# A change to a kernel

A Trainium2 kernel in raw Bass. Each change is traced through the code before it is run; then its result is given, and at the end why.

## The inputs

From the reference program:

~~~python
kernel_name = 'mk_seq_preln_d2_jaxref_r8_d3afc8'
~~~

The reference program's inputs, by name, type and shape:

~~~text
L0_attn_x: float32 [8, 512, 128]
L0_attn_wq: float32 [128, 16, 64]
L0_attn_bq: float32 [16, 64]
L0_attn_wk: float32 [128, 16, 64]
L0_attn_bk: float32 [16, 64]
L0_attn_wv: float32 [128, 16, 64]
L0_attn_bv: float32 [16, 64]
L0_attn_wo: float32 [16, 64, 128]
L0_attn_bo: float32 [128]
L0_ffn_w_gate: float32 [352, 128]
L0_ffn_w_up: float32 [352, 128]
L0_ffn_w_down: float32 [128, 352]
L1_attn_Wq: float32 [128, 16, 8]
L1_attn_Wk: float32 [128, 16, 8]
L1_attn_Wv: float32 [128, 16, 8]
L1_attn_Wout: float32 [16, 8, 128]
L1_ffn_norm_w: float32 [128]
L1_ffn_w1: float32 [512, 128]
L1_ffn_w3: float32 [512, 128]
L1_ffn_w2: float32 [128, 512]
L1_ffn_gate_w: float32 [8, 128]
L1_ffn_a1: float32 [8, 16, 128]
L1_ffn_b1: float32 [8, 512, 16]
L1_ffn_a3: float32 [8, 16, 128]
L1_ffn_b3: float32 [8, 512, 16]
L1_ffn_a2: float32 [8, 16, 512]
L1_ffn_b2: float32 [8, 128, 16]
~~~

## The kernel

This version passes the check below. Parts that the changes do not touch are left out, as marked.

~~~python
from contextlib import ExitStack
import numpy as np
import concourse.bass as bass
# ... lines 4 to 9 stand in the diff
AX = mybir.AxisListType
P = 128
NB, S, D = 8, 512, 128
NT = S // P
HD = 1024
NC0 = HD // P
EPS_LN, EPS_ATT, EPS_RMS = 1e-5, 1e-6, 1e-6
I0 = 352
QB = 16
KT0 = [(0, 128), (128, 128), (256, 96)]
H1, DH = 16, 8
F1, E1, R1 = 512, 8, 16
NF = F1 // P
# ... lines 23 to 27 left out
class Steps:
    def __init__(self, eng, sem, i=0, per=0):
        self.eng, self.sem, self.base, self.n, self.per = eng, sem, (i * per if per else 0), 0, per
    def step(self, ins):
        ins.then_inc(self.sem, 1)
        self.n += 1
        return self.base + self.n
    def wait(self, value=None):
        self.eng.wait_ge(self.sem, self.base + self.n if value is None else value)
# ... lines 37 to 41 left out
def wait_apart(eng, turns, sem, value):
    eng.wait_ge(sem, value)
    eng.sem_inc(turns, 1)
LAST = NB - 1
RING = 4
RING_BANKS = (1, 2, 3, 7)
def is_seq(i, b):
    return isinstance(i, int) and i == b
def wait_if(eng, sem, value):
    if not isinstance(value, int) or value > 0:
        eng.wait_ge(sem, value)
# ... lines 53 to 58 left out
def seq(i):
    return bass.ds(i * S, S)
def tile_of(buf, i, t):
    return buf[:, bass.ds(i * NT + t, 1), :].rearrange("p a d -> p (a d)")
def statistics(nc, g, dve, ch, src, k=0):
    for t in range(NT):
        ch.step(nc.vector.bn_stats(g.st[:, k, t, :], src(t)))
    wait_apart(dve, g.turns_v, ch.sem, ch.base + ch.n)
# ... lines 67 to 70 left out
def apply_norm(nc, g, dve, ch, src, dst, ready, skip=0, k=0):
    dve.wait_ge(g.factor_ready, ready)
    for t in range(NT):
        ch.step(nc.vector.tensor_scalar(dst(t), src(t)[:, skip:D], g.mv[:, k, t, 0:1], g.factor[:, k, t:t + 1], ALU.subtract, ALU.mult))
    ch.wait()
def norm_factor(nc, g, pool, ch, ready, rms=False, k=0):
    wait_apart(pool, g.turns_g, g.stats_ready, ready)
    ch.link(nc.gpsimd.tensor_scalar(g.vare[:], g.mv[:, k, :, 1], EPS_LN, 1.0, ALU.add, ALU.mult))
# ... lines 79 to 82 left out
    ch.link(nc.gpsimd.tensor_tensor(g.vare[:], g.fac1[:], g.fac1[:], ALU.mult))
    ch.link(nc.gpsimd.tensor_tensor(g.vare[:], g.vare[:], g.mv[:, k, :, 1], ALU.mult))
    wait_apart(pool, g.turns_g, ch.sem, ch.base + ch.n)
    ch.link(nc.gpsimd.tensor_scalar(g.vare[:], g.vare[:], EPS_RMS, 1.0, ALU.add, ALU.mult))
    ch.link(nc.gpsimd.tensor_tensor(g.vare[:], g.vare[:], g.mhalf[:], ALU.pow))
    nc.gpsimd.tensor_tensor(g.factor[:, k, :], g.fac1[:], g.vare[:], ALU.mult).then_inc(g.factor_ready, 1)
# ... lines 89 to 110 left out
def attention0(nc, g, w):
    X, XN, xs, xT, PRE, ident = g.X, g.XN, g.xs, g.xT, g.PRE, g.ident
    with ExitStack() as ctx:
        def sb(name, shape, dt=F32):
            return ctx.enter_context(nc.sbuf_tensor(name, shape, dt))
        def sem(name):
            return ctx.enter_context(nc.semaphore(name))
        PS = g.PS
# ... lines 119 to 132 left out
        x0_loaded, x_loaded, w_loaded = sem("x0_loaded"), sem("x_loaded"), sem("a_w_loaded")
        consts, w_ready, dve_setup = sem("a_consts"), sem("a_w_ready"), sem("a_dve_setup")
        dve_norm, normed, staged = sem("a_dve_norm"), sem("a_normed"), sem("a_staged")
        turned, xT_ready, kq_ready, e_ready = sem("a_turned"), sem("a_xT_ready"), sem("a_kq_ready"), sem("a_e_ready")
        elu_ready = sem("a_elu_ready")
        kq_done, g_ready, g_read, ks_ready = sem("a_kq_done"), sem("a_g_ready"), sem("a_g_read"), sem("a_ks_ready")
        kv_steps, av_ready, aw_ready = sem("a_kv_steps"), sem("a_av_ready"), sem("a_aw_ready")
        ln_ready, z_ready, ratio_ready = sem("a_ln_ready"), sem("a_z_ready"), sem("a_ratio_ready")
        out_ready, out_kept = sem("a_out_ready"), sem("a_out_kept")
        w_steps, w_quantised, padded = sem("a_w_steps"), sem("a_w_quantised"), sem("a_padded")
# ... lines 143 to 147 left out
        def _(sp):
# ... lines 149 to 155 left out
            for dst, src in loads:
                sp.dma_start(dst, src).then_inc(w_loaded, 16)
# ... lines 158 to 161 left out
            for dst, src in g.later_loads:
                sp.dma_start(dst, src).then_inc(g.later_loaded, 16)
# ... lines 164 to 166 left out
        def _(pe):
            def turn_x(i):
                pe.wait_ge(staged, i * 16 + 16)
                wait_if(pe, xT_ready, i)
# ... lines 171 to 173 left out
            def k_or_q(i, u):
                if u == 0:
                    pe.wait_ge(xT_ready, i + 1)
                wait_if(pe, kq_done, i * 16 + u + 1 - RING)
                bank = PS[:, RING_BANKS[u % RING], :]
# ... lines 179 to 193 left out
            def output(i, slot, chunks):
# ... lines 195 to 201 left out
                if chunks[-1] == NC0 - 1:
                    ins.then_inc(out_ready, 1)
# ... lines 204 to 222 left out
        def _(act):
            def keep_x(i):
                act.wait_ge(turned, i + 1)
                nc.scalar.activation(xT[:, :], PS[:, 0, :], ACT.Copy).then_inc(xT_ready, 1)
            def log(i, slot, c):
                if c == 0:
                    act.wait_ge(ks_ready, i + 1)
                nc.scalar.activation(Qs[:, slot, c, :], Qs[:, slot, c, :], ACT.Ln, bias=eps_c[:, 0:1], scale=ks[:, c:c + 1]).then_inc(ln_ready, 1)
            def quotient(i, slot, c):
                act.wait_ge(ln_ready, i * NC0 + c + 2)
                nc.scalar.activation(Qs[:, slot, c:c + 2, :], Qs[:, slot, c:c + 2, :], ACT.Exp, bias=lneps[:, 0:1], scale=-1.0).then_inc(z_ready, 1)
# ... lines 234 to 253 left out
        def _(pool):
# ... lines 255 to 258 left out
            def weigh(i):
                pool.wait_ge(av_ready, i + 1)
                wait_if(pool, out_ready, i)
                nc.gpsimd.tensor_tensor(AW[:, :, :], WO[:, :, :], av[:, :].unsqueeze(2).broadcast_to([P, NC0, D]), ALU.mult).then_inc(aw_ready, 1)
            def ratio(i, slot, c):
                wait_apart(pool, g.turns_g, z_ready, i * 4 + c // 2 + 1)
                nc.gpsimd.tensor_scalar(Qs[:, slot, c:c + 2, :], Qs[:, slot, c:c + 2, :], -1.0, 1.0, ALU.mult, ALU.add).then_inc(ratio_ready, 1)
# ... lines 266 to 282 left out
            for r in (2, 5, 8):
                nc.gpsimd.memset(g.ffn_w[:, r, :], 0.0).then_inc(padded, 1)
# ... lines 285 to 290 left out
        def _(dve):
# ... lines 292 to 299 left out
            def key_sums(i):
# ... lines 301 to 304 left out
                nc.vector.tensor_tensor(GV[:, :, :], gps, WVT[:, :, :], ALU.mult).then_inc(g_read, 1)
# ... lines 306 to 313 left out
                nc.vector.tensor_tensor(av[:, :], kv[:, :], rk[:, :], ALU.mult).then_inc(av_ready, 1)
            def keep_output(i):
                dve.wait_ge(out_ready, i + 1)
                nc.vector.tensor_copy(PRE[:, seq(i)], PS[:, 6, :]).then_inc(out_kept, 1)
# ... lines 318 to 345 left out
            nc.vector.tensor_tensor(WK[:], WK[:], wk_row[:], ALU.subtract).then_inc(dve_setup, 1)
            nc.vector.tensor_tensor(WQ[:], WQ[:], wq_row[:], ALU.subtract).then_inc(dve_setup, 1)
# ... lines 348 to 351 left out
            nc.vector.tensor_tensor(WVT[:, :, :], WVT[:, :, :], rk[:, :].unsqueeze(2).broadcast_to([P, NC0, P]), ALU.subtract).then_inc(dve_setup, 1)
# ... lines 353 to 365 left out
class Projection:
    def __init__(self, nc, g, sb, sem):
# ... lines 368 to 372 left out
        self.xT, self.qkf, self.rem = (g.PRE[:, 2 * k * S:2 * (k + 1) * S].rearrange("p (m s) -> p m s", m=2) for k in range(3))
        self.qk_rows = nc.dram_tensor("qk_rows", [2, 2, 2, 51, NPAIR * S], BF16, kind="Internal").ap()
        (self.staged, self.turned, self.xT_ready, self.q_ready, self.k_ready, self.qf_ready, self.kf_ready, self.part1,
         self.part2, self.rem1, self.part3, self.parts_out, self.s_ready, self.max_ready) = (sem("p_" + n) for n in (
             "staged", "turned", "xT_ready", "q_ready", "k_ready", "qf_ready", "kf_ready", "part1", "part2", "rem1",
             "part3", "parts_out", "s_ready", "max_ready"))
        self.rows_in = [sem("p_rows_in%d" % h) for h in range(NHALF)]
# ... lines 380 to 391 left out
    def rows(self, sp, n, slot, h):
# ... lines 393 to 396 left out
        for par in range(2):
            own, heads = slice(64 * par, 64 * par + 51), slice(4 * h, 4 * h + 4)
            for m, dst in enumerate((self.qS[own, slot, heads, :], self.kS[own, slot, heads, :])):
                src = self.qk_rows[slot, m, par].rearrange("r (a s) -> r a s", a=NPAIR)[:, heads, :]
                sp.dma_start(dst, src).then_inc(self.rows_in[h], 16)
# ... lines 402 to 406 left out
    def project(self, pe, i, slot, weight, done):
        pe.wait_ge(self.xT_ready, i + 1)
        self.nc.tensor.matmul(self.g.PS[:, 0, :], weight[:, :], self.xT[:, slot, :], start=True, stop=True).then_inc(done, 1)
    def keep_x(self, act, i, slot):
        act.wait_ge(self.turned, i + 1)
        self.nc.scalar.activation(self.xT[:, slot, :], self.g.PS[:, 0, :], ACT.Copy).then_inc(self.xT_ready, 1)
    def keep(self, act, i, m, done, kept):
# ... lines 414 to 416 left out
        self.nc.scalar.activation(self.qkf[:, m, :], self.g.PS[:, 0, :], ACT.Copy, scale=(DH ** -0.5 if m == 0 else 1.0)).then_inc(kept, 1)
        act.wait_ge(kept, i + 1)
        self.nc.scalar.activation(self.parts[:, m, 0, :], self.qkf[:, m, :], ACT.Copy).then_inc(self.part1, 1)
    def second_part(self, act, i, m):
        act.wait_ge(self.rem1, i * 2 + m + 1)
        self.nc.scalar.activation(self.parts[:, m, 1, :], self.rem[:, m, :], ACT.Copy).then_inc(self.part2, 1)
    def first_rest(self, pool, i, m):
        pool.wait_ge(self.part1, i * 2 + m + 1)
        self.nc.gpsimd.tensor_tensor(self.rem[:, m, :], self.qkf[:, m, :], self.parts[:, m, 0, :], ALU.subtract).then_inc(self.rem1, 1)
    def third_part(self, pool, i, m):
        pool.wait_ge(self.part2, i * 2 + m + 1)
        self.nc.gpsimd.tensor_tensor(self.parts[:, m, 2, :], self.rem[:, m, :], self.parts[:, m, 1, :], ALU.subtract).then_inc(self.part3, 1)
def ffn0(nc, g):
    X, XN, PRE, ident, PS, pr = g.X, g.XN, g.PRE, g.ident, g.PS, g.projection
    with ExitStack() as ctx:
        def sb(name, shape, dt=F32):
            return ctx.enter_context(nc.sbuf_tensor(name, shape, dt))
        def sem(name):
            return ctx.enter_context(nc.semaphore("b_" + name))
# ... lines 436 to 443 left out
        (gelu_ready, staged, turned, att_added, xq_ready, xq_turned, xqT_ready, gate_ready, silu_ready, h_made, hq_ready,
         hq_turned, hqT_ready, down_ready, down_added, xq_steps, h_steps, final_steps, w_turned, w_kept,
         h_rounded, up_ready, rescale_steps, cleared, cleared2, fixed_out, xn_ready, x_rounded, tail_steps,
         out_normed) = (sem(n) for n in (
# ... lines 448 to 458 left out
        def _(sp):
            def stage(i):
                if not is_seq(i, 0):
                    sp.wait_ge(turned, i)
                sp.dma_start(gs[:, :], PRE[:, seq(i)]).then_inc(staged, 16)
# ... lines 464 to 469 left out
            for slot in range(2):
                for m in range(2):
                    for par in range(2):
                        sp.dma_start(pr.qk_rows[slot, m, par, 48:51, :].rearrange("r (a s) -> r a s", a=NPAIR),
                                     pr.fixed[:, m, :].unsqueeze(1).broadcast_to([3, NPAIR, S])).then_inc(fixed_out, 16)
# ... lines 475 to 484 left out
        def _(pe):
# ... lines 486 to 497 left out
            def gate_up(i, half):
                if half == 0:
                    pe.wait_ge(xqT_ready, i + 1)
                if not (half == 0 and is_seq(i, 0)):
                    pe.wait_ge(h_made, i * 2 + half)
# ... lines 503 to 507 left out
            def down(i, half):
                pe.wait_ge(hq_ready, i * 2 + half + 1)
                if not (half == 0 and is_seq(i, 0)):
                    pe.wait_ge(hqT_ready, (i * 2 + half) * 2)
# ... lines 512 to 515 left out
                pe.wait_ge(hqT_ready, (i * 2 + half) * 2 + 2)
# ... lines 517 to 560 left out
        def _(act):
            def keep_xq(i):
                act.wait_ge(xq_turned, i + 1)
                nc.scalar.activation(xqT[:, :], PS[:, 0, :], ACT.Copy).then_inc(xqT_ready, 1)
            def silu(i, half):
                act.wait_ge(gate_ready, i * 2 + half + 1)
                if not (half == 0 and is_seq(i, 0)):
                    act.wait_ge(h_made, i * 2 + half)
                nc.scalar.activation(sg[:, :, :], PS[:, 2:4, 0:I0], ACT.Silu).then_inc(silu_ready, 1)
            def keep_h(i, half):
                act.wait_ge(hq_turned, i * 2 + half + 1)
                if not (half == 0 and is_seq(i, 0)):
                    act.wait_ge(down_ready, i * 2 + half)
                nc.scalar.activation(hqT[:, :, 0:2, :], PS[:, 6:8, 0:2 * P].rearrange("p b (r n) -> p b r n", r=2), ACT.Copy).then_inc(hqT_ready, 1)
                nc.scalar.activation(hqT[0:96, :, 2, :], PS[0:96, 6:8, 2 * P:3 * P], ACT.Copy).then_inc(hqT_ready, 1)
# ... lines 576 to 608 left out
            for part in (slice(0, S), slice(S, NB * S)):
                nc.scalar.activation(PRE[:, part], PRE[:, part], ACT.Gelu_apprx_tanh, bias=g.bo_c[:, 0:1]).then_inc(gelu_ready, 1)
            nc.scalar.preload_act_table_set("silu_and_others")
            act.wait_ge(w_turned, 2)
            nc.scalar.activation(g.wgT[:, :], PS[:, 2, 0:I0], ACT.Copy).then_inc(w_kept, 1)
            nc.scalar.activation(g.wuT[:, :], PS[:, 3, 0:I0], ACT.Copy).then_inc(w_kept, 1)
            nc.scalar.activation(g.wdT[:, 0:2, :], PS[:, 4, 0:2 * P].rearrange("p (r n) -> p r n", r=2), ACT.Copy).then_inc(w_kept, 1)
            nc.scalar.activation(g.wdT[0:96, 2, :], PS[0:96, 4, 2 * P:3 * P], ACT.Copy).then_inc(w_kept, 1)
# ... lines 617 to 624 left out
        def _(pool):
            def factor(n, k):
# ... lines 627 to 632 left out
                wait_apart(pool, g.turns_g, ch.sem, ch.base + ch.n)
                nc.gpsimd.tensor_scalar(shift[:, k, :], shift[:, k, :], -1.0, 1.0, ALU.mult, ALU.mult).then_inc(g.factor_ready, 1)
# ... lines 635 to 640 left out
            def rescale_h(i, half):
                pool.wait_ge(h_rounded, i * 2 + half + 1)
                ch = Steps(pool, rescale_steps, i * 2 + half, 1)
                rescale(nc.gpsimd, ch, hh[:, half, :, :].rearrange("p j (b k) -> p (j b) k", k=QB), q_h[half]).then_inc(hq_ready, 1)
# ... lines 645 to 674 left out
        def _(dve):
            def whole(i):
                return X[:, bass.ds(i * NT, NT), :].rearrange("p a d -> p (a d)")
            def add_att(i):
                dve.wait_ge(turned, i + 1)
                nc.vector.tensor_tensor(whole(i), whole(i), PS[:, 0, :], ALU.add).then_inc(att_added, 1)
# ... lines 681 to 693 left out
            def make_h(i, half):
                dve.wait_ge(up_ready, i * 2 + half + 1)
                dve.wait_ge(silu_ready, i * 2 + half + 1)
                if not is_seq(i, 0):
                    dve.wait_ge(hq_turned, i * 2 + half - 1)
                nc.vector.tensor_tensor(hh[:, half, :, :], sg[:, :, :], PS[:, 4:6, 0:I0], ALU.mult).then_inc(h_made, 1)
            def quantise_h(i, half):
                dve.wait_ge(h_made, i * 2 + half + 1)
                if not is_seq(i, 0):
                    dve.wait_ge(hq_ready, i * 2 + half - 1)
                ch = Steps(dve, h_steps, i * 2 + half, QSTEPS)
                quantise(nc, ch, hh[:, half, :, :].rearrange("p j (b k) -> p (j b) k", k=QB), q_h[half]).then_inc(h_rounded, 1)
                ch.end()
            def add_down(i):
                dve.wait_ge(down_ready, i * 2 + 2)
                nc.vector.tensor_tensor(whole(i), whole(i), PS[:, 1, :], ALU.add).then_inc(down_added, 1)
# ... lines 710 to 744 left out
def ring(n, last=False):
    return (n if last else n + (n >= 14) + (n >= 34)) % 3
def attention1(nc, g):
    X, XN, xs, ident, PS = g.X, g.XN, g.xs, g.ident, g.PS
    with ExitStack() as ctx:
        def sb(name, shape, dt=F32):
            return ctx.enter_context(nc.sbuf_tensor(name, shape, dt))
        def sem(name):
            return ctx.enter_context(nc.semaphore("c_" + name))
        OTs, onT = g.PRE[:, 6 * S:7 * S], g.PRE[:, 7 * S:8 * S]
        halves = sb("halves", [P, 4, P], BF16)
# ... lines 756 to 764 left out
        qS, kS, xT = pr.qS, pr.kS, pr.xT
        turned, xT_ready, q_ready, k_ready, qf_ready, kf_ready, rows_in, s_ready, max_ready = (
            pr.turned, pr.xT_ready, pr.q_ready, pr.k_ready, pr.qf_ready, pr.kf_ready, pr.rows_in, pr.s_ready, pr.max_ready)
        scm = nc.dram_tensor("max_rows", [NHALF, 2, 3, 4 * S], BF16, kind="Internal").ap()
        consts, v_done, v_ready, max_read, max_steps, m_parts, m_turned, m_row = (sem(n) for n in (
            "consts", "v_done", "v_ready", "max_read", "max_steps", "m_parts", "m_turned", "m_row"))
        m_out, m_in = ([sem(n + str(h)) for h in range(NHALF)] for n in ("m_out", "m_in"))
        (exp_ready, masked, pv_ready, ot_kept, ot_turned, rc_ready, o_normed, on_turned, onT_ready,
         att_ready, att_added, norm_steps) = (sem(n) for n in (
# ... lines 774 to 816 left out
        def _(pe):
# ... lines 818 to 836 left out
            def maxima(i, slot, quad, u, ring_pair):
                if u == 0 and quad % 2 == 0:
                    pe.wait_ge(rows_in[quad // 2], i * 64 + 64)
                for n in range(0, len(UNIT_MAX[u]), 2):
                    both = UNIT_MAX[u][n:n + 2]
                    for j, col, k in both:
                        q, key = operands(slot, quad, j)
                        W, bank = (k + 1) * P, PS[:, 1 + 2 * ring_pair + j % 2, :]
# ... lines 845 to 851 left out
            def scores(i, slot, quad, u, ring_pair):
                if u == 0 and quad % 2 == 0:
                    pe.wait_ge(m_in[quad // 2], i * 32 + 32)
                for j, col, k in UNIT_MAX[u]:
                    q, key = operands(slot, quad, j)
                    kt, W = 3 - k, (k + 1) * P
# ... lines 858 to 860 left out
            def weighted_v(i, slot, quad, kts):
# ... lines 862 to 865 left out
                for kt in kts:
                    u0, W = {0: (0, 512), 1: (2, 384), 2: (4, 256), 3: (2, 128)}[kt]
# ... lines 868 to 889 left out
            def project_v(i, slot):
                pe.wait_ge(xT_ready, i + 1)
# ... lines 892 to 1009 left out
        def _(act):
            def keep_v(i, slot):
                act.wait_ge(v_done, i + 1)
                nc.scalar.activation(VA[:, slot, :, :, 0:DH], PS[:, 0, :].rearrange("p (t h e) -> p t h e", t=NT, e=DH), ACT.Copy).then_inc(v_ready, 1)
            def keep_maxima(i, h):
                act.wait_ge(m_turned, i * 2 + h + 1)
                wait_if(act, m_out[h], i * 16)
                nc.scalar.activation(mrow[:, h, :], PS[0:24, 0, :].bitcast(BF16)[:, 0:S], ACT.Copy).then_inc(m_row, 1)
            def keep_ot(i, quad):
                act.wait_ge(pv_ready, i * 4 + quad + 1)
                wait_if(act, ot_turned, i * 4 + quad)
                nc.scalar.activation(OTs[:, :], PS[:, 7, :], ACT.Copy).then_inc(ot_kept, 1)
            def keep_on(i):
                act.wait_ge(on_turned, i + 1)
                nc.scalar.activation(onT[:, :], PS[:, 0, :], ACT.Copy).then_inc(onT_ready, 1)
# ... lines 1025 to 1071 left out
        def _(pool):
# ... lines 1073 to 1076 left out
            def period(i, slot):
                first, last = is_seq(i, 0), is_seq(i, LAST)
                for step, (quad, u) in enumerate(STEPS):
                    wait_apart(pool, g.turns_g, exp_ready, i * 20 + step + 1)
                    banks = PT[:, quad % 2, u, :].rearrange("p (b n) -> p b n", b=4 if u == 4 else 2)
                    for c in ((0, 3 * P) if u in (2, 3) else (0,)):
                        v = banks[:, :, c:c + P]
                        nc.gpsimd.affine_select(out=v, in_=v, pattern=[[0, 4 if u == 4 else 2], [1, P]], compare_op=ALU.is_ge,
                                                fill=0.0, base=0, channel_multiplier=-1).then_inc(masked, 1)
# ... lines 1086 to 1103 left out
        def _(dve):
# ... lines 1105 to 1117 left out
            def split_maxima(i, h):
                dve.wait_ge(max_read, i * 20 + 10 * h + 10)
                ch = Steps(dve, max_steps, i * 2 + h, 3)
                hs = slice(4 * h, 4 * h + 4)
# ... lines 1122 to 1124 left out
                ch.link(nc.vector.tensor_tensor(mr, nm, mp(0), ALU.subtract))
                ch.link(nc.vector.tensor_copy(mp(1), mr))
                nc.vector.tensor_tensor(mp(2), mr, mp(1), ALU.subtract).then_inc(m_parts, 1)
                ch.end()
            def divide(i, quad):
# ... lines 1130 to 1133 left out
                nc.vector.tensor_tensor(on[:, :, 4 * quad:4 * quad + 4, :], ot[:, :, :, 0:DH],
                                        rc[:, :, :].unsqueeze(3).broadcast_to([P, NT, 4, DH]), ALU.mult).then_inc(o_normed, 1)
# ... lines 1136 to 1146 left out
            def period(i, slot):
                first, last = is_seq(i, 0), is_seq(i, LAST)
                for step, (quad, u) in enumerate(STEPS):
# ... lines 1150 to 1161 left out
            nc.vector.tensor_copy(halves[:, :, :], g.halves_f[:, :, :]).then_inc(consts, 1)
            nc.vector.tensor_copy(identb[:, :], ident[:, :]).then_inc(consts, 1)
            for n, (quad, u) in enumerate(STEPS):
# ... lines 1165 to 1169 left out
            add(LAST)
            apply(LAST)
def ffn1(nc, g, out):
    X, XN, xs, ident, PS = g.X, g.XN, g.xs, g.ident, g.PS
    NS = 22
    with ExitStack() as ctx:
        def sb(name, shape, dt=F32):
            return ctx.enter_context(nc.sbuf_tensor(name, shape, dt))
        def sem(name):
# ... lines 1179 to 1185 stand in the diff
        oh = sb("oh", [P, 2, NT, E1])
        ohl = sb("ohl", [P, 2, NT, E1])
        top = sb("top", [P, 2, NT])
        gap, gap_tanh = sb("gap", [P, NT]), sb("gap_tanh", [P, NT])
# ... lines 1190 to 1208 stand in the diff
        def _(sp):
            def stage(i):
                if not is_seq(i, 0):
                    sp.wait_ge(turned, i)
                sp.dma_start(xs[:, :, :], XN[:, bass.ds(i * NT, NT), :]).then_inc(staged, 16)
            def store(i):
                sp.wait_ge(added, i + 1)
                sp.dma_start(out[bass.ds(i, 1), :, :].rearrange("b (t p) d -> p (b t) d", p=P),
                             X[:, bass.ds(i * NT, NT), :]).then_inc(stored, 16)
            stage(0)
            stage(1)
            with sp.Fori(0, NB - 2) as j:
                stage(j + 2)
                store(j)
            store(NB - 2)
            store(LAST)
# ... lines 1225 to 1245 stand in the diff
                tgt = PS[0:NS, 0, :].bitcast(BF16)
                for t in range(NT):
                    ins = nc.tensor.transpose(tgt[:, t * P:(t + 1) * P], sel[:, t, :], identb[:, :])
                ins.then_inc(sel_turned, 1)
            def masks(i, k):
                if k == 0:
# ... lines 1252 to 1286 stand in the diff
                for t in range(NT):
                    ts_ = slice(t * P, (t + 1) * P)
                    for f in range(NF):
                        nc.tensor.matmul(PS[:, 1, ts_], asum[:, f, ts_], g.w2t[:, f, :], start=(f == 0), stop=False)
                    ins = nc.tensor.matmul(PS[:, 1, ts_], cm[:, ts_], g.b2t[:, :], start=False, stop=True)
                ins.then_inc(out_ready, 1)
            def turn(i, slot):
                first, last = is_seq(i, 0), is_seq(i, LAST)
                for n in range(8):
# ... lines 1296 to 1298 left out
                    elif n == 1:
                        if not last:
                            logits(i + 1, 1 - slot)
                            low_rank(i + 1, 1 - slot)
                        if not first:
                            down(i - 1)
                    elif n == 4 and not last:
                        turn_selection(i + 1)
                    elif n in (5, 6) and not last:
# ... lines 1308 to 1328 stand in the diff
            def second_weight(i):
                act.wait_ge(top_ready, i + 1)
                nc.scalar.activation(gap_tanh[:, :], gap[:, :], ACT.Tanh, scale=0.5).then_inc(tanh_ready, 1)
            def keep_selection(i):
                act.wait_ge(sel_turned, i + 1)
# ... lines 1334 to 1340 stand in the diff
                    act.wait_ge(h_ready, i * 8 + n + 1)
                    wait_if(act, act_ready, i * 8 + n - 1)
                    nc.scalar.activation(sg[:, n % 2, :], PS[:, 4 + 2 * (f % 2), :], ACT.Silu).then_inc(silu_ready, 1)
                    if last:
                        continue
                    if n == 0:
# ... lines 1347 to 1352 stand in the diff
                        keep_selection(i + 1)
                    elif n in (5, 6):
# ... lines 1355 to 1363 stand in the diff
                keep_mask(0, 0, k)
            in_pairs(act, turn)
        @block.gpsimd
        def _(pool):
# ... lines 1368 to 1377 stand in the diff
            four = [P, NT, E1, E1]
            def rank_experts(i):
                dve.wait_ge(lg_ready, i + 1)
                ch = Steps(dve, rank_steps, i, 9)
                mine, other = lg[:, :, :].unsqueeze(3).broadcast_to(four), lg[:, :, :].unsqueeze(2).broadcast_to(four)
                b4, s4 = (b[:, :, :].rearrange("p t (e o) -> p t e o", o=E1) for b in (beats, same))
                ch.step(nc.vector.tensor_tensor(b4, other, mine, ALU.is_gt))
                ch.link(nc.vector.tensor_tensor(s4, other, mine, ALU.is_equal))
                ch.link(nc.vector.tensor_tensor(same[:, :, :], same[:, :, :], g.before[:, :].unsqueeze(1).broadcast_to([P, NT, 64]), ALU.mult))
# ... lines 1387 to 1390 left out
                ch.link(nc.vector.tensor_tensor(ohl[:, :, :, :], oh[:, :, :, :], lg[:, :, :].unsqueeze(1).broadcast_to([P, 2, NT, E1]), ALU.mult))
                ch.link(nc.vector.tensor_reduce(top[:, :, :], ohl[:, :, :, :], AX.X, ALU.add))
                ch.end()
                nc.vector.tensor_tensor(gap[:, :], top[:, 1, :], top[:, 0, :], ALU.subtract).then_inc(top_ready, 1)
            def select(i):
                ch = Steps(dve, weight_steps, i, 8)
                ch.step(nc.vector.tensor_copy(sel[:, :, 0:E1], oh[:, 0, :, :]))
                ch.step(nc.vector.tensor_tensor(sel[:, :, E1:2 * E1], oh[:, 1, :, :], oh[:, 0, :, :], ALU.subtract))
                dve.wait_ge(tanh_ready, i + 1)
                ch.step(nc.vector.tensor_scalar(wt[:, 0, :], gap_tanh[:, :], -0.5, 0.5, ALU.mult, ALU.add))
                ch.link(nc.vector.tensor_scalar(wt[:, 1, :], gap_tanh[:, :], 0.5, 0.5, ALU.mult, ALU.add))
                part = lambda k: sel[:, :, 16 + k:20 + k:3].rearrange("p t s -> p s t")
                ch.link(nc.vector.tensor_copy(part(0), wt[:, :, :]))
                ch.link(nc.vector.tensor_tensor(wrem[:, :, :], wt[:, :, :], part(0), ALU.subtract))
                ch.link(nc.vector.tensor_copy(part(1), wrem[:, :, :]))
# ... lines 1406 to 1421 stand in the diff
                Xb = X[:, bass.ds(i * NT, NT), :].rearrange("p a d -> p (a d)")
                dve.wait_ge(out_ready, i + 1)
                nc.vector.tensor_tensor(Xb, Xb, PS[:, 1, :], ALU.add).then_inc(added, 1)
            def turn(i, slot):
                first, last = is_seq(i, 0), is_seq(i, LAST)
# ... lines 1427 to 1449 stand in the diff
    with ExitStack() as ctx:
        def sb(name, shape, dt=F32):
            return ctx.enter_context(nc.sbuf_tensor(name + "_sb", shape, dt))
        def sem(name):
            return ctx.enter_context(nc.semaphore(name))
        g = Shared()
        g.PS = ctx.enter_context(nc.psum_tensor("PS", [P, 8, 512], F32))
        g.X = sb("X", [P, NB * NT, D])
        g.XN = sb("XN", [P, (NB + 1) * NT, D])
        g.xs = sb("xs", [P, NT, D])
        g.xT = sb("xT", [P, S])
        g.st, g.mv, g.factor = sb("st", [P, 2, NT, 6]), sb("mv", [P, 2, NT, 2]), sb("factor", [P, 2, NT])
        g.fac1, g.vare, g.mhalf = (sb(n, [P, NT]) for n in ("fac1", "vare", "mhalf"))
# ... lines 1463 to 1479 stand in the diff
            (g.a1t, w["a1t"]), (g.a3t, w["a3t"]), (g.b2t, w["b2t"]), (g.gwt, w["gwt"]), (g.before, w["rank_h"]), (g.spread_f, w["spread_h"]))]
        g.later_loads += [(g.bo_c[:], w["bo0"])]
        for r, (k0, kn) in enumerate(KT0):
            g.later_loads += [(g.ffn_w[0:kn, r, :], w["wg"][k0:k0 + kn, :]), (g.ffn_w[0:kn, 3 + r, :], w["wu"][k0:k0 + kn, :]),
                              (g.ffn_w[:, 6 + r, 0:kn], w["wd"][:, k0:k0 + kn])]
        g.later_loaded = sem("later_loaded")
        g.turns_v, g.turns_g, g.turns_s = sem("turns_v"), sem("turns_g"), sem("turns_s")
        g.stats_ready, g.factor_ready = sem("stats_ready"), sem("factor_ready")
        g.pool_steps_a, g.pool_steps_b, g.pool_steps_c = (sem("pool_steps_" + n) for n in "abc")
        attention0(nc, g, w)
        with ExitStack() as operands:
            def operand(name, shape, dt=F32):
                return operands.enter_context(nc.sbuf_tensor(name, shape, dt))
            g.projection = Projection(nc, g, operand, sem)
# ... lines 1494 to 1499 stand in the diff
    g = {k: np.asarray(v) for k, v in a.items()}
    f = {}
    f["x"] = c(g["L0_attn_x"])
    f["wq0"] = c(g["L0_attn_wq"].reshape(D, HD))
    f["wk0"] = c(g["L0_attn_wk"].reshape(D, HD))
    f["wv0t"] = c(g["L0_attn_wv"].reshape(D, NC0, P).transpose(2, 1, 0))
    f["bq0"] = c(g["L0_attn_bq"].reshape(1, HD))
    f["bk0"] = c(g["L0_attn_bk"].reshape(1, HD))
    f["bv0t"] = c(g["L0_attn_bv"].reshape(NC0, P).T)
    f["wo0"] = c(g["L0_attn_wo"].reshape(NC0, P, D).transpose(1, 0, 2))
    f["bo0"] = c(g["L0_attn_bo"].reshape(D, 1))
    f["wg"], f["wu"], f["wd"] = (c(g["L0_ffn_" + n]) for n in ("w_gate", "w_up", "w_down"))
    perm = lambda m: c(m.reshape(D, H1 // 2, 2, DH).transpose(0, 2, 3, 1).reshape(D, P))
    f["wq1"], f["wk1"] = perm(g["L1_attn_Wq"]), perm(g["L1_attn_Wk"])
    f["wv1"] = c(g["L1_attn_Wv"].reshape(D, P))
    f["wout1"] = c(g["L1_attn_Wout"].reshape(P, D))
    f["norm_w"] = c(g["L1_ffn_norm_w"].reshape(D, 1))
    f["w1t"], f["w3t"] = c(g["L1_ffn_w1"].T), c(g["L1_ffn_w3"].T)
    f["w2t"] = c(g["L1_ffn_w2"].reshape(D, NF, P).transpose(2, 1, 0))
    f["gwt"] = c(g["L1_ffn_gate_w"].T)
    f["a1t"], f["a3t"] = (c(g["L1_ffn_" + n].reshape(P, D).T) for n in ("a1", "a3"))
    f["b1t"], f["b3t"] = (c(g["L1_ffn_" + n].transpose(0, 2, 1).reshape(P, F1)) for n in ("b1", "b3"))
    f["a2t"] = c(g["L1_ffn_a2"].reshape(P, NF, P).transpose(2, 1, 0))
    f["b2t"] = c(g["L1_ffn_b2"].transpose(0, 2, 1).reshape(P, D))
# ... lines 1524 to 1528 left out
    e, o = np.arange(E1)[:, None], np.arange(E1)[None, :]
    f["rank_h"] = np.broadcast_to((o < e).astype(np.float32).reshape(1, 64), (P, 64)).copy()
    sp = np.zeros((22, 4, P), np.float32)
    for ee in range(E1):
# ... lines 1533 to 1538 left out
_OUT = ("out_0_dram", (NB, S, D))
def kernel(**inputs):
# ... lines 1541 to 1544 left out
    for name, a in layout(inputs).items():
        arrays[f"in_{name}_dram"] = a
        args[name] = nc.dram_tensor(f"in_{name}_dram", a.shape, mybir.dt.from_np(a.dtype), kind="ExternalInput").ap()
# ... lines 1548 to 1551 left out
~~~

## The check

Each version is built for the chip and then run in the instruction-level simulator with its race detector on. The run must end, and the outputs must be finite and agree with the reference within bounds. A version can fail by a data race, a semaphore race, a deadlock, NaN or inf, wrong values, a read of memory that it has not written, or a refusal by the build. The simulator fills memory that was never written with NaN and refuses most reads of bytes that still belong to an earlier tile.

## Change 1, to the kernel above

~~~diff
--- before.py
+++ after.py
@@ -4,6 +4,7 @@
 from concourse import mybir
 F32 = mybir.dt.float32
 BF16 = mybir.dt.bfloat16
+F32R = mybir.dt.float32r
 I32 = mybir.dt.int32
 ALU = mybir.AluOpType
 ACT = mybir.ActivationFunctionType
@@ -1179,7 +1180,7 @@
             return ctx.enter_context(nc.semaphore("d_" + name))
         identb = sb("identb_d", [P, P], BF16)
         spread = sb("spread", [NS, 4, P], BF16)
-        xT = sb("xT_d", [P, 2, S])
+        xTh, xTl = sb("xTh_d", [P, 2, S], F32R), sb("xTl_d", [P, 2, S], F32R)
         lg = sb("lg", [P, NT, E1])
         beats, same = sb("beats", [P, NT, E1 * E1]), sb("same", [P, NT, E1 * E1])
         rank = sb("rank", [P, NT, E1])
@@ -1190,19 +1191,29 @@
         wt, wrem = sb("wt", [P, 2, NT]), sb("wrem", [P, 2, NT])
         sel = sb("sel", [P, NT, NS], BF16)
         selT = sb("selT", [NS, S], BF16)
-        M = sb("M", [P, 2, 4, S])
-        um = sb("um", [P, 2, 2, 2, S])
+        M, W = sb("M", [P, 2, 2, S], BF16), sb("W", [P, 2, 2, S])
+        uh, ul = sb("uh", [P, 2, S]), sb("ul", [P, 2, S])
+        umh, uml = sb("umh", [P, 2, 2, 2, S], F32R), sb("uml", [P, 2, 2, 2, S], F32R)
         sg = sb("sg_d", [P, 2, S])
-        acts = sb("acts", [P, 2, NF, S])
+        acts = g.PRE[:, :].rearrange("p (s f n) -> p s f n", s=2, f=NF)
         asum = sb("asum", [P, NF, S])
         cm, cd = sb("cm", [P, S]), sb("cd", [P, S])
+        def half(name, shape):
+            return sb(name, shape, F32R)
+        (w1h, w1l), (w3h, w3l), (b1h, b1l), (b3h, b3l) = ((half(n + "h", [P, F1]), half(n + "l", [P, F1])) for n in ("w1", "w3", "b1", "b3"))
+        (a1h, a1l), (a3h, a3l) = ((half(n + "h", [P, P]), half(n + "l", [P, P])) for n in ("a1", "a3"))
+        gwh, gwl = half("gwh", [P, E1]), half("gwl", [P, E1])
+        split = [(g.gwt, gwh, gwl), (g.a1t, a1h, a1l), (g.a3t, a3h, a3l), (g.w1t, w1h, w1l), (g.w3t, w3h, w3l), (g.b1t, b1h, b1l),
+                 (g.b3t, b3h, b3l)]
         (setup, staged, turned, xT_ready, logits_ready, lg_ready, top_ready, tanh_ready, sel_ready, sel_turned, selT_ready,
-         u_ready, m_ready, m_kept, um_ready, h_ready, silu_ready, act_ready, weighted, asum_ready, c_ready, cm_steps,
-         cm_ready, out_ready, added, rank_steps, weight_steps, stored) = (sem(n) for n in (
+         u_ready, m_ready, m_kept, umh_ready, h_ready, silu_ready, act_ready, weighted, asum_ready, c_ready, cm_steps,
+         cm_ready, out_ready, added, rank_steps, weight_steps, stored, xTl_ready, uh_ready, ul_ready, uml_ready,
+         const_high, const_low) = (sem(n) for n in (
              "setup", "staged", "turned", "xT_ready", "logits_ready", "lg_ready", "top_ready", "tanh_ready", "sel_ready",
-             "sel_turned", "selT_ready", "u_ready", "m_ready", "m_kept", "um_ready", "h_ready", "silu_ready", "act_ready",
+             "sel_turned", "selT_ready", "u_ready", "m_ready", "m_kept", "umh_ready", "h_ready", "silu_ready", "act_ready",
              "weighted", "asum_ready", "c_ready", "cm_steps", "cm_ready", "out_ready", "added", "rank_steps",
-             "weight_steps", "stored"))
+             "weight_steps", "stored", "xTl_ready", "uh_ready", "ul_ready", "uml_ready", "const_high", "const_low"))
+        MASK_BANKS = (1, 0, 2, 3)
         block = ctx.enter_context(nc.Block())
         STEPS = [(0, 0), (1, 0), (0, 1), (1, 1), (2, 0), (3, 0), (2, 1), (3, 1)]
         @block.sync
@@ -1225,21 +1236,30 @@
             sp.wait_ge(stored, 16 * NB)
         @block.tensor
         def _(pe):
+            def halves(bank, weight, high, low, start, stop, skip=False):
+                nc.tensor.matmul(bank, weight[0], low, start=start, stop=False, skip_group_check=skip)
+                nc.tensor.matmul(bank, weight[0], high, start=False, stop=False, skip_group_check=skip)
+                return nc.tensor.matmul(bank, weight[1], high, start=False, stop=stop, skip_group_check=skip)
             def turn_x(i):
                 pe.wait_ge(staged, i * 16 + 16)
-                wait_if(pe, cm_ready, i - 1)
+                wait_if(pe, uml_ready, i * 2)
                 for t in range(NT):
                     ins = nc.tensor.transpose(PS[:, 0, t * P:(t + 1) * P], xs[:, t, :], ident[:])
                 ins.then_inc(turned, 1)
             def logits(i, slot):
                 pe.wait_ge(xT_ready, i + 1)
+                pe.wait_ge(xTl_ready, i + 1)
                 for t in range(NT):
-                    ins = nc.tensor.matmul(PS[:, 0, t * E1:(t + 1) * E1], xT[:, slot, t * P:(t + 1) * P], g.gwt[:, :], start=True, stop=True)
+                    dst, ts_ = PS[:, 0, t * E1:(t + 1) * E1], slice(t * P, (t + 1) * P)
+                    nc.tensor.matmul(dst, xTl[:, slot, ts_], gwh[:, :], start=True, stop=False)
+                    nc.tensor.matmul(dst, xTh[:, slot, ts_], gwh[:, :], start=False, stop=False)
+                    ins = nc.tensor.matmul(dst, xTh[:, slot, ts_], gwl[:, :], start=False, stop=True)
                 ins.then_inc(logits_ready, 1)
             def low_rank(i, slot):
-                wait_if(pe, um_ready, i * 4)
-                nc.tensor.matmul(PS[:, 2, :], g.a1t[:, :], xT[:, slot, :], start=True, stop=True)
-                nc.tensor.matmul(PS[:, 3, :], g.a3t[:, :], xT[:, slot, :], start=True, stop=True).then_inc(u_ready, 1)
+                wait_if(pe, cm_ready, i - 1)
+                for m, weight in enumerate(((a1h, a1l), (a3h, a3l))):
+                    ins = halves(PS[:, 2 + m, :], [a[:, :] for a in weight], xTh[:, slot, :], xTl[:, slot, :], True, True)
+                ins.then_inc(u_ready, 1)
             def turn_selection(i):
                 pe.wait_ge(sel_ready, i + 1)
                 pe.wait_ge(lg_ready, i + 1)
@@ -1252,35 +1272,35 @@
                     pe.wait_ge(selT_ready, i + 1)
                     wait_if(pe, added, i - 1)
                 elif k >= 2:
-                    pe.wait_ge(m_kept, i * 4 + k - 1)
-                nc.tensor.matmul(PS[:, 1 - k % 2, :], spread[:, k, :], selT[:, :], start=True, stop=True).then_inc(m_ready, 1)
+                    pe.wait_ge(uh_ready, i + 1)
+                    pe.wait_ge(ul_ready, i + 1)
+                nc.tensor.matmul(PS[:, MASK_BANKS[k], :], spread[:, k, :], selT[:, :], start=True, stop=True).then_inc(m_ready, 1)
             def hidden(i, slot, n):
                 f, s = STEPS[n]
                 fs, b = slice(f * P, (f + 1) * P), 4 + 2 * (f % 2)
                 if s == 0:
                     wait_if(pe, act_ready, i * 8 + n - 1)
-                    for m, (base, low) in enumerate(((g.w1t, g.b1t), (g.w3t, g.b3t))):
-                        nc.tensor.matmul(PS[:, b + m, :], base[:, fs], xT[:, slot, :], start=True, stop=False)
+                    for m, (base, low) in enumerate((((w1h, w1l), (b1h, b1l)), ((w3h, w3l), (b3h, b3l)))):
+                        halves(PS[:, b + m, :], [a[:, fs] for a in base], xTh[:, slot, :], xTl[:, slot, :], True, False)
                         if m == 0 and n == 0:
-                            pe.wait_ge(um_ready, i * 4 + 4)
-                        ins = nc.tensor.matmul(PS[:, b + m, :], low[:, fs], um[:, slot, m, 0, :], start=False, stop=True)
+                            pe.wait_ge(umh_ready, i * 2 + 2)
+                            pe.wait_ge(uml_ready, i * 2 + 2)
+                        ins = halves(PS[:, b + m, :], [a[:, fs] for a in low], umh[:, slot, m, 0, :], uml[:, slot, m, 0, :], False, True)
                 else:
                     pe.wait_ge(act_ready, i * 8 + n - 1)
-                    for m, low in enumerate((g.b1t, g.b3t)):
-                        ins = nc.tensor.matmul(PS[:, b + m, :], low[:, fs], um[:, slot, m, 1, :], start=False, stop=True,
-                                               skip_group_check=True)
+                    for m, low in enumerate(((b1h, b1l), (b3h, b3l))):
+                        ins = halves(PS[:, b + m, :], [a[:, fs] for a in low], umh[:, slot, m, 1, :], uml[:, slot, m, 1, :],
+                                     False, True, skip=True)
                 ins.then_inc(h_ready, 1)
             def down_low_rank(i):
                 for f in range(NF):
                     pe.wait_ge(asum_ready, i * 4 + f + 1)
-                    if f == 0 and is_seq(i, LAST):
-                        pe.wait_ge(added, i)
-                    elif f == 0:
+                    if f == 0 and not is_seq(i, LAST):
                         pe.wait_ge(m_kept, i * 4 + 7)
-                    nc.tensor.matmul(PS[:, 1, :], g.a2t[:, f, :], asum[:, f, :], start=(f == 0), stop=(f == NF - 1))
+                    nc.tensor.matmul(PS[:, 2, :], g.a2t[:, f, :], asum[:, f, :], start=(f == 0), stop=(f == NF - 1))
                     if f == 0 and not is_seq(i, LAST):
                         pe.wait_ge(m_kept, i * 4 + 8)
-                    ins = nc.tensor.matmul(PS[:, 0, :], g.a2t[:, f, :], acts[:, 1, f, :], start=(f == 0), stop=(f == NF - 1))
+                    ins = nc.tensor.matmul(PS[:, 3, :], g.a2t[:, f, :], acts[:, 1, f, :], start=(f == 0), stop=(f == NF - 1))
                 ins.then_inc(c_ready, 1)
             def down(i):
                 pe.wait_ge(cm_ready, i + 1)
@@ -1308,21 +1328,27 @@
                         masks(i + 1, 2 * n - 10)
                         masks(i + 1, 2 * n - 9)
                 down_low_rank(i)
-            pe.wait_ge(setup, 5)
+            pe.wait_ge(setup, 2)
             turn_x(0)
+            pe.wait_ge(const_low, 3)
             logits(0, 0)
             low_rank(0, 0)
             turn_selection(0)
             for k in range(4):
                 masks(0, k)
             pe.wait_ge(m_kept, 4)
+            pe.wait_ge(const_low, len(split))
             in_pairs(pe, turn)
             down(LAST)
         @block.scalar
         def _(act):
             def keep_x(i, slot):
                 act.wait_ge(turned, i + 1)
-                nc.scalar.activation(xT[:, slot, :], PS[:, 0, :], ACT.Copy, scale=g.norm_w[:, 0:1]).then_inc(xT_ready, 1)
+                nc.scalar.activation(xTh[:, slot, :], PS[:, 0, :], ACT.Copy, scale=g.norm_w[:, 0:1]).then_inc(xT_ready, 1)
+            def keep_u(i):
+                act.wait_ge(u_ready, i + 1)
+                wait_if(act, umh_ready, i * 2)
+                nc.scalar.activation(uh[:, :, :].bitcast(F32R), PS[:, 2:4, :], ACT.Copy, scale=2.0).then_inc(uh_ready, 1)
             def keep_logits(i):
                 act.wait_ge(logits_ready, i + 1)
                 nc.scalar.activation(lg[:, :, :], PS[:, 0, 0:NT * E1].rearrange("p (t e) -> p t e", e=E1), ACT.Copy).then_inc(lg_ready, 1)
@@ -1334,7 +1360,7 @@
                 nc.scalar.activation(selT[:, :], PS[0:NS, 0, :].bitcast(BF16)[:, 0:S], ACT.Copy).then_inc(selT_ready, 1)
             def keep_mask(i, slot, k):
                 act.wait_ge(m_ready, i * 4 + k + 1)
-                nc.scalar.activation(M[:, slot, k, :], PS[:, 1 - k % 2, :], ACT.Copy).then_inc(m_kept, 1)
+                nc.scalar.activation((M if k < 2 else W)[:, slot, k % 2, :], PS[:, MASK_BANKS[k], :], ACT.Copy).then_inc(m_kept, 1)
             def turn(i, slot):
                 first, last = is_seq(i, 0), is_seq(i, LAST)
                 for n, (f, s) in enumerate(STEPS):
@@ -1347,6 +1373,7 @@
                         keep_x(i + 1, 1 - slot)
                     elif n == 1:
                         keep_logits(i + 1)
+                        keep_u(i + 1)
                     elif n == 2:
                         second_weight(i + 1)
                     elif n == 4:
@@ -1355,9 +1382,13 @@
                         keep_mask(i + 1, 1 - slot, 2 * n - 10)
                         keep_mask(i + 1, 1 - slot, 2 * n - 9)
             nc.scalar.preload_act_table_set("silu_and_others")
-            act.wait_ge(setup, 5)
+            for whole, high, low in split[0:3]:
+                nc.scalar.activation(high[:], whole[:], ACT.Copy).then_inc(const_high, 1)
             keep_x(0, 0)
+            for whole, high, low in split[3:]:
+                nc.scalar.activation(high[:], whole[:], ACT.Copy).then_inc(const_high, 1)
             keep_logits(0)
+            keep_u(0)
             second_weight(0)
             keep_selection(0)
             for k in range(4):
@@ -1368,10 +1399,13 @@
             def turn(i, slot):
                 for n, (f, s) in enumerate(STEPS):
                     pool.wait_ge(act_ready, i * 8 + n + 1)
-                    nc.gpsimd.tensor_tensor(acts[:, s, f, :], acts[:, s, f, :], M[:, slot, 2 + s, :], ALU.mult).then_inc(weighted, 1)
+                    nc.gpsimd.tensor_tensor(acts[:, s, f, :], acts[:, s, f, :], W[:, slot, s, :], ALU.mult).then_inc(weighted, 1)
                     if s == 1:
                         pool.wait_ge(weighted, i * 8 + n + 1)
                         nc.gpsimd.tensor_tensor(asum[:, f, :], acts[:, 0, f, :], acts[:, 1, f, :], ALU.add).then_inc(asum_ready, 1)
+            for n, (whole, high, low) in enumerate(split):
+                pool.wait_ge(const_high, n + 1)
+                nc.gpsimd.tensor_tensor(low[:], whole[:], high[:].bitcast(F32), ALU.subtract).then_inc(const_low, 1)
             in_pairs(pool, turn)
         @block.vector
         def _(dve):
@@ -1406,16 +1440,29 @@
                 ch.link(nc.vector.tensor_tensor(part(2), wrem[:, :, :], part(1), ALU.subtract))
                 ch.end()
                 dve.sem_inc(sel_ready, 1)
-            def mask_u(i, slot):
-                dve.wait_ge(u_ready, i + 1)
-                for k in range(2):
-                    dve.wait_ge(m_kept, i * 4 + k + 1)
-                    for m in range(2):
-                        nc.vector.tensor_tensor(um[:, slot, m, k, :], M[:, slot, k, :], PS[:, 2 + m, :], ALU.mult).then_inc(um_ready, 1)
+            def keep_x_low(i, slot):
+                dve.wait_ge(xT_ready, i + 1)
+                nc.vector.scalar_tensor_tensor(out=xTl[:, slot, :], in0=PS[:, 0, :], scalar=g.norm_w[:, 0:1], in1=xTh[:, slot, :].bitcast(F32),
+                                               op0=ALU.mult, op1=ALU.subtract).then_inc(xTl_ready, 1)
+            def keep_u_low(i):
+                dve.wait_ge(uh_ready, i + 1)
+                wait_if(dve, uml_ready, i * 2)
+                nc.vector.scalar_tensor_tensor(out=ul[:, :, :], in0=PS[:, 2:4, :], scalar=2.0, in1=uh[:, :, :],
+                                               op0=ALU.mult, op1=ALU.subtract).then_inc(ul_ready, 1)
+            def mask_bank(k):
+                return PS[:, MASK_BANKS[k], :].unsqueeze(1).broadcast_to([P, 2, S])
+            def mask_u_high(i, slot, k):
+                dve.wait_ge(m_kept, i * 4 + k + 1)
+                nc.vector.tensor_tensor(umh[:, slot, :, k, :], uh[:, :, :], mask_bank(k), ALU.mult).then_inc(umh_ready, 1)
+            def mask_u_low(i, slot, k):
+                dve.wait_ge(ul_ready, i + 1)
+                dve.wait_ge(m_kept, i * 4 + k + 1)
+                nc.vector.tensor_tensor(uml[:, slot, :, k, :], ul[:, :, :], mask_bank(k), ALU.mult).then_inc(uml_ready, 1)
             def mask_c(i, slot):
                 dve.wait_ge(c_ready, i + 1)
-                nc.vector.tensor_tensor(cm[:, :], M[:, slot, 0, :], PS[:, 1, :], ALU.mult).then_inc(cm_steps, 1)
-                nc.vector.tensor_tensor(cd[:, :], M[:, slot, 1, :], PS[:, 0, :], ALU.mult).then_inc(cm_steps, 1)
+                for dst, k, bank in ((cm, 0, 2), (cd, 1, 3)):
+                    nc.vector.scalar_tensor_tensor(out=dst[:, :], in0=M[:, slot, k, :], scalar=2.0, in1=PS[:, bank, :],
+                                                   op0=ALU.mult, op1=ALU.mult).then_inc(cm_steps, 1)
                 dve.wait_ge(cm_steps, i * 2 + 2)
                 nc.vector.tensor_tensor(cm[:, :], cm[:, :], cd[:, :], ALU.add).then_inc(cm_ready, 1)
             def add_out(i):
@@ -1427,23 +1474,32 @@
                 for n, (f, s) in enumerate(STEPS):
                     dve.wait_ge(silu_ready, i * 8 + n + 1)
                     nc.vector.tensor_tensor(acts[:, s, f, :], sg[:, n % 2, :], PS[:, 5 + 2 * (f % 2), :], ALU.mult).then_inc(act_ready, 1)
-                    if n == 1:
+                    if n == 0 and not last:
+                        keep_x_low(i + 1, 1 - slot)
+                    elif n == 1:
                         if not last:
                             rank_experts(i + 1)
+                            keep_u_low(i + 1)
                         if not first:
                             add_out(i - 1)
                     elif n == 2 and not last:
                         select(i + 1)
-                    elif n == 6 and not last:
-                        mask_u(i + 1, 1 - slot)
+                    elif n == 5 and not last:
+                        mask_u_high(i + 1, 1 - slot, 0)
+                    elif n == 7 and not last:
+                        mask_u_low(i + 1, 1 - slot, 0)
+                        mask_u_high(i + 1, 1 - slot, 1)
+                        mask_u_low(i + 1, 1 - slot, 1)
                 mask_c(i, slot)
             nc.vector.tensor_copy(identb[:, :], ident[:, :]).then_inc(setup, 1)
             nc.vector.tensor_copy(spread[:, :, :], g.spread_f[:, :, :]).then_inc(setup, 1)
-            for b in (g.b1t, g.b3t, g.b2t):
-                nc.vector.tensor_scalar(b[:, :], b[:, :], 2.0, None, ALU.mult).then_inc(setup, 1)
+            keep_x_low(0, 0)
             rank_experts(0)
+            keep_u_low(0)
             select(0)
-            mask_u(0, 0)
+            for k in range(2):
+                mask_u_high(0, 0, k)
+                mask_u_low(0, 0, k)
             in_pairs(dve, turn)
             add_out(LAST)
 def build(nc, **w):
@@ -1463,17 +1519,20 @@
         g.ident = sb("ident", [P, P])
         g.PRE = sb("PRE", [P, NB * S])
         g.bo_c = sb("bo_c", [P, 1])
-        g.ffn_w = sb("ffn_w", [P, 9, D])
-        g.wgT, g.wuT = sb("wgT", [P, I0]), sb("wuT", [P, I0])
-        g.wdT = sb("wdT", [P, 3, D])
-        g.wq1, g.wk1, g.wv1, g.wout1 = (sb(n, [P, P]) for n in ("wq1", "wk1", "wv1", "wout1"))
-        g.halves_f = sb("halves_f", [P, 4, P])
         g.norm_w = sb("norm_w", [P, 1])
         g.w1t, g.w3t, g.b1t, g.b3t = (sb(n, [P, F1]) for n in ("w1t", "w3t", "b1t", "b3t"))
         g.w2t, g.a2t = sb("w2t", [P, NF, P]), sb("a2t", [P, NF, P])
         g.a1t, g.a3t, g.b2t = (sb(n, [P, P]) for n in ("a1t", "a3t", "b2t"))
         g.gwt, g.before = sb("gwt", [P, E1]), sb("before", [P, 64])
         g.spread_f = sb("spread_f", [22, 4, P])
+        early = ExitStack()
+        def until_ffn1(name, shape, dt=F32):
+            return early.enter_context(nc.sbuf_tensor(name + "_sb", shape, dt))
+        g.ffn_w = until_ffn1("ffn_w", [P, 9, D])
+        g.wgT, g.wuT = until_ffn1("wgT", [P, I0]), until_ffn1("wuT", [P, I0])
+        g.wdT = until_ffn1("wdT", [P, 3, D])
+        g.wq1, g.wk1, g.wv1, g.wout1 = (until_ffn1(n, [P, P]) for n in ("wq1", "wk1", "wv1", "wout1"))
+        g.halves_f = until_ffn1("halves_f", [P, 4, P])
         g.later_loads = [(d_[:], s_) for d_, s_ in (
             (g.wq1, w["wq1"]), (g.wk1, w["wk1"]), (g.wv1, w["wv1"]), (g.wout1, w["wout1"]), (g.halves_f, w["halves_h"]), (g.norm_w, w["norm_w"]),
             (g.w1t, w["w1t"]), (g.w3t, w["w3t"]), (g.b1t, w["b1t"]), (g.b3t, w["b3t"]), (g.w2t, w["w2t"]), (g.a2t, w["a2t"]),
@@ -1494,6 +1553,7 @@
             g.VA = operand("VA", [P, 2, NT, H1, 32])
             ffn0(nc, g)
             attention1(nc, g)
+        early.close()
         ffn1(nc, g, w["out"])
 def layout(a):
     c = np.ascontiguousarray
~~~

### Trace

1. The hunks, in the diff's order.
   - F32R is a new dtype name.
   - ffn1 buffers: `xT` becomes `xTh`/`xTl`; `M` becomes bf16 with 2 masks; `W` is new; `um` becomes `uh`, `ul`, `umh`, `uml`; `acts` becomes a view of `g.PRE`; there are split constants.
   - Semaphores: `um_ready` goes; `umh_ready`, `xTl_ready`, `uh_ready`, `ul_ready`, `uml_ready`, `const_high`, `const_low` come.
   - PE: three-product `halves`; new waits in `turn_x`, `logits`, `low_rank`, `masks`, `hidden`; `down_low_rank` moves to banks 2 and 3; `setup` wait drops to 2.
   - ACT: `keep_x` to `xTh`, new `keep_u`, `keep_mask` by `MASK_BANKS`, constant highs.
   - Pool: `W`, constant lows.
   - DVE: `keep_x_low`, `keep_u_low`, `mask_u_high/low`, `mask_c` with factor 2; the scaling of b1, b3, b2 goes.
   - build: `ffn_w`, `wgT`, `wuT`, `wdT`, `wq1`..`wout1`, `halves_f` go to `early`, closed before ffn1.

2. Space and lifetimes. Printed globals in ffn1 come to about 72 KB per partition: X 16384, XN 18432, PRE 16384, weights about 14 KB, the rest small. ffn1 adds about 102 KB: `umh`+`uml` 32768, `xTh`+`xTl` 8192, `uh`+`ul` 8192, `W` 8192, asum 8192, split constants about 18.5 KB. About 174 KB stands far below the 208 KiB that the Trainium skill gives as usable SBUF. `early` opens after the lasting tensors and closes after `operands`, so the stack order holds. No printed ffn1 line reads an early tensor. Does `acts` collide with PRE's last users `OTs` and `onT`? They belong to attention1, an earlier stage; stages already reuse one another's scratch, with each in its own Block. The view is 2*4*512 = 4096 elements, exactly NB*S.

3. Constants. Is anything read before it is written? ACT writes `split[0:3]` (gwt, a1t, a3t), `const_high` 3, then `keep_x(0)`, then the other four, reaching 7. Pool waits `n + 1` and subtracts. PE waits `const_low, 3` before `logits(0, 0)`, and `len(split)` = 7 before `hidden`. Lows imply their highs through Pool's wait. The removed `setup` 3..5 covered the scaling of b1t, b3t and b2t, which is gone. ACT's lost `setup` wait protected no remaining copy: `identb` and `spread` are read only by PE, which waits 2. The DMA of these weights was already read at the start of this block by DVE without a local wait, so its wait belongs to an earlier stage.

4. Arithmetic. Formerly b1, b3 and b2 were doubled. Now `scale=2.0` doubles u in `uh`, `ul` uses `scalar=2.0`, and `mask_c` multiplies by 2.0 for b2. All three are covered. `M` in bf16 holds 0 and ±1 (one-hot and difference), exact; the real weights stay fp32 in `W`. `halves` gives wh*xl + wh*xh + wl*xh, leaving out only low times low. `logits` runs four column groups one after another in bank 0; each `start` clears the bank's bits, but earlier columns are already finished.

5. Bank 0 by hand, sequence 1 made during turn 0. `turn_x(1)` waits `uml_ready` 2: `mask_u_low(0,0,1)`, the last reader of mask 1 in bank 0, is done, and it followed ACT's `m_kept`. ACT reads for `xTh`, then DVE after `xT_ready`; they do not collide. `logits(1)` waits both 2s. `turn_selection(1)` waits `lg_ready` 2. `masks(1,0)` waits `selT_ready` 2, which also precedes `masks(1,1)` into bank 0. ACT then DVE read it in order by `m_kept` 6. Turn 1 starts `hidden` with `uml_ready` 4. The chain is whole.

6. Bank 1. `masks(i+1, 0)` waits `added` i, so `down(i-1)` has been read. ACT then DVE read it through `m_kept`. `down(i)` in turn i+1 follows `hidden`'s `uml_ready` 2i+4 on PE. For the last turn `down(LAST)` has `cm_ready` 8 and the bank was freed by the earlier `add_out`; the printed `cm` update comes after `add_out(LAST-1)` on DVE. No unordered pair.

7. Banks 2 and 3. `low_rank(i+1)` waits `cm_ready` i, so `mask_c(i-1)` has finished with them. ACT reads both for `uh`; DVE waits `uh_ready`. `masks` k=2,3 wait `uh_ready` and `ul_ready` i+2. `down_low_rank(i)` waits `m_kept` 4i+7 and 4i+8, exactly masks 2 and 3 of i+1. At LAST no masks were made; the previous reader is `mask_c(6)`, and `down(6)` on PE already waited `cm_ready` 7. That closes the removed `added` wait too, since bank 1 is no longer written there.

8. SBUF reuse. `uh` is single: `keep_u(1)` waits `umh_ready` 2. The other reader, `keep_u_low(0)`, stands earlier on DVE, a FIFO. `ul` waits `uml_ready` likewise. `umh` slot 1-slot is written at n=5 of turn i, after `silu_ready`, hence after PE left turn i-1. `W[1-slot]` was read by Pool in turn i-1; PE waited `asum_ready` 4i there before producing turn i. `M[1-slot]` was read by `mask_c(i-1)`, ahead of `added` i. `xTh`/`xTl` slots are similarly behind `h_ready`.

9. Could it hang? Prologue: ACT highs → Pool lows → PE `logits`; DVE `keep_x_low(0)` needs only ACT. `keep_u_low(0)` needs `keep_u(0)`, issued after `keep_logits`. `select` needs the tanh, whose `top_ready` is issued earlier. Middle turn: DVE at n=0 first increments `act_ready`, then waits ACT's `keep_x`; at n=1 it waits logits and u, which PE issues after `hidden` n=1 and before n=2's need of `act_ready` 8i+1. At n=5 DVE waits mask 0, which PE issues after `hidden` 5; `hidden` 6 and 7 need act counts up to 8i+6, already given. Each count is 2 per sequence for `umh` and `uml`. No cycle.

10. Operand legality. DVE operations take one PSUM tensor each: `mask_bank` with `uh`/`ul`, PS 2:4 with `uh`, PS bank with `M`. Pool touches SBUF only. F32R matmul operands are all written as F32R; the moving size is 512 or 8 and outputs stay within one bank. The Trainium skill does not say what further rules float32r matmuls have, a remaining doubt.

11. Forecast: no fault was found. The riskiest new access is DVE reading masks straight from PSUM banks 0 and 1; `wait_if(pe, uml_ready, i * 2)` and `hidden`'s `uml_ready` wait close it. What remains is float32r precision in ranking, which the split should carry.

Verdict before the run: it passes the check (chance of passing: 82 in 100).

### Result

The version passed the check. It also gave the right result on a Trainium2 chip.

## Why change 1 passed

A near version failed with a data race:

~~~text
PsumBankConflict: PSUM bank conflict (core 0): Activation READ(PS) and the earlier DVE READ(PS) both use PSUM bank 1, partitions 0-31, and nothing orders them: the earlier instruction is DVE instruction #1234 and engine Activation is only synchronized with DVE instructions through #1233.
Prior Instruction I-9695 : DVE TensorTensor wait:S[d_m_ready]>=1 out=[dt.float32r@umh_set:[[4096, 128], [1024, 2], [1, 512]]] in=[dt.float32@uh_set:[[1024, 128], [1, 1024]], dt.float32@PS_set+512:[[4096, 128], [0, 2], [1, 512]]] op=AluOpType.mult  update:S[d_umh_ready]++1
[cut]
~~~

From that version to this one:

~~~diff
--- before.py
+++ after.py
@@ -1453,9 +1453,9 @@
                 return PS[:, MASK_BANKS[k], :].unsqueeze(1).broadcast_to([P, 2, S])
             def mask_u_high(i, slot, k):
-                dve.wait_ge(m_ready, i * 4 + k + 1)
+                dve.wait_ge(m_kept, i * 4 + k + 1)
                 nc.vector.tensor_tensor(umh[:, slot, :, k, :], uh[:, :, :], mask_bank(k), ALU.mult).then_inc(umh_ready, 1)
             def mask_u_low(i, slot, k):
                 dve.wait_ge(ul_ready, i + 1)
-                dve.wait_ge(m_ready, i * 4 + k + 1)
+                dve.wait_ge(m_kept, i * 4 + k + 1)
                 nc.vector.tensor_tensor(uml[:, slot, :, k, :], ul[:, :, :], mask_bank(k), ALU.mult).then_inc(uml_ready, 1)
             def mask_c(i, slot):
~~~

The easiest place to break is the new DVE read of the masks straight from PSUM. `keep_mask` on ACT reads `PS[:, MASK_BANKS[k], :]` after `m_ready`; `mask_u_high` and `mask_u_low` read the same bank on DVE through `mask_bank(k)`. In the passing version both DVE functions use `dve.wait_ge(m_kept, i * 4 + k + 1)`, and `m_kept` is incremented by ACT's read itself, so DVE starts after that read has completed.

The near version waited on `m_ready`, which PE's mask matmul raises for both engines. Its message shows a DVE TensorTensor waiting `S[d_m_ready]>=1`, reading `PS_set+512` (bank 1) and writing `umh_set`: `mask_u_high(0, 0, 0)`. The Activation read in bank 1 is likely `keep_mask(0, 0, 0)`, since its instruction is not printed.

The deciding rule is in the message and in the Trainium skill's PSUM page: two engines may not use one bank and quadrant at once, reads against reads included. The PSUM page measured this pairing as `PSUM_COLLISION` on trn2; no chip run of the near version is shown.

PE's later overwrite is ordered separately: bank 0 by `wait_if(pe, uml_ready, i * 2)`, bank 1 by `hidden`'s wait on `uml_ready` before `down`, and by `added` for the next mask 0.

The trace in hindsight. The forecast was right. Steps 5 and 6 decided it: "ACT then DVE read it in order by `m_kept` 6" is mask 1 of sequence 1, 1*4+1+1 = 6; bank 1 takes `m_kept` 5. Step 11 is incomplete: the two `uml_ready` lines it names guard PE's overwrite, while the ACT and DVE reads are kept apart by `m_kept`. The counts in steps 7 and 9 hold: `m_kept` 4i+7 and 4i+8, and `act_ready` 8i+6 for the last `hidden`. Step 4's "0 and ±1" rests partly on left-out lines that fill the spread matrix, and step 9's order of `hidden` within PE's turn on others. The result settles step 10's doubt about float32r operands and step 11's about precision, for this kernel and these inputs.

To carry over. When a change makes a second engine read a PSUM bank that another engine also reads, check that one reader waits on the other reader's completion: a semaphore from the matmul that wrote the bank releases both together.
